# A change to a kernel

A Trainium2 kernel in Tile for eight cores. Each change is traced through the code before it is run; then its result is given, and at the end why.

## The inputs

From the reference program:

~~~python
kernel_name = 'mk_decoder_preln_d1_seqx_r4_1612eb'
~~~

The reference program's inputs, by name, type and shape, before any split over the cores:

~~~text
x: bfloat16 [16, 256, 512]
ctx_2048: bfloat16 [16, 256, 512]
L0_attn_Wq: bfloat16 [512, 512]
L0_attn_bq: bfloat16 [512]
L0_attn_Wk: bfloat16 [512, 512]
L0_attn_bk: bfloat16 [512]
L0_attn_Wv: bfloat16 [512, 512]
L0_attn_bv: bfloat16 [512]
L0_attn_Wo: bfloat16 [512, 512]
L0_attn_bo: bfloat16 [512]
L0_attn_slopes: bfloat16 [16]
L0_xattn_ssm_kernel: bfloat16 [32, 512]
L0_xattn_D: bfloat16 [32]
L0_ffn_router_gate: bfloat16 [8, 512]
L0_ffn_expert_gate_up: bfloat16 [8, 512, 512]
L0_ffn_expert_down: bfloat16 [8, 256, 512]
~~~

## The kernel

This version passes the check below.

~~~python
import numpy as np
import ml_dtypes
import concourse.bass as bass
from concourse import mybir
from concourse.replica_groups import get_cc_xor_peer_info
BF = mybir.dt.bfloat16
F32 = mybir.dt.float32
ALU = mybir.AluOpType
ACT = mybir.ActivationFunctionType
GROUPS = [list(range(8))]
EPS = 1e-5
def input_shard_spec():
    c = ("core_a", "core_b", "hbm")
    return {"x": (c, None, None), "ctx_2048": (c, None, None)}
def view(ap, off, dims):
    return bass.AP(ap.tensor, ap.offset + off, [list(ap.ap[0])] + [list(d) for d in dims])
def kernel(tc, ins, outs):
    nc = tc.nc
    out = outs[0]
    X = ins["x"][:, :, :].rearrange("b (h p) e -> p (b h) e", p=128)
    C = ins["ctx_2048"][:, :, :].rearrange("b (h p) e -> p (b h) e", p=128)
    j = np.arange(128)[:, None]
    x3 = np.arange(384)[None, :]
    const_np = np.concatenate([np.eye(128), -np.abs(j - x3 + 128)], axis=1).astype(ml_dtypes.bfloat16)
    const_d = nc.inline_tensor(const_np, name="const_ia")
    sel_np = np.zeros((8, 8, 128), np.float32)
    for e in range(8):
        sel_np[e, e, :] = 1.0
    sel_d = nc.inline_tensor(sel_np.reshape(8, 1024).astype(ml_dtypes.bfloat16), name="const_sel")
    kpad_d = nc.dram_tensor("kpad", [32, 640], BF)
    with tc.sbuf_pool(name="one", bufs=1) as one, \
         tc.sbuf_pool(name="s4", bufs=10) as s4, \
         tc.sbuf_pool(name="rot", bufs=2) as rot, \
         tc.sbuf_pool(name="small", bufs=1) as small, \
         tc.tile_pool(name="dr", bufs=1, space=bass.MemoryType.DRAM) as dr, \
         tc.psum_pool(name="psc", bufs=3) as psc, \
         tc.psum_pool(name="ptp", bufs=2) as ptp, \
         tc.psum_pool(name="pac", bufs=3) as pac:
        def t4(name):
            return s4.tile([128, 2112], BF, name=name, tag="s4k")
        def sc(name):
            return psc.tile([128, 512], F32, name=name, tag="sc")
        def acc(name):
            return pac.tile([128, 512], F32, name=name, tag="acc")
        def tp(name, dt=BF):
            return ptp.tile([128, 512], dt, name=name, tag="tp")
        xt = one.tile([128, 4, 512], BF, name="xt")
        nc.sync.dma_start(out=xt[:, 0:2, :], in_=X[:, 0:2, :])
        cst = one.tile([128, 512], BF, name="cst")
        nc.scalar.dma_start(out=cst[:], in_=const_d[:, :])
        kp = small.tile([32, 640], BF, name="kp")
        slp = small.tile([128, 16], BF, name="slp")
        nc.scalar.dma_start(out=slp[:], in_=ins["L0_attn_slopes"][:].partition_broadcast(128))
        nc.gpsimd.memset(kp[:, 0:128], 0.0)
        brow = small.tile([8, 128], BF, name="brow")
        nc.gpsimd.dma_start(out=brow[0:4, :], in_=ins["L0_attn_bq"][:].rearrange("(c p) -> c p", p=128))
        nc.gpsimd.dma_start(out=brow[4:8, :], in_=ins["L0_attn_bk"][:].rearrange("(c p) -> c p", p=128))
        ident = cst[:, 0:128]
        A = cst[:, 128:512]
        wn = {}
        def load_w(nm, eng):
            t = t4("wn" + nm)
            eng.dma_start(out=t[:, 0:2048].rearrange("p (c e) -> p c e", c=4),
                          in_=ins["L0_attn_W" + nm][:, :].rearrange("(c p) e -> p c e", p=128))
            wn[nm] = t[:, 0:2048].rearrange("p (c e) -> p c e", c=4)
        load_w("q", nc.scalar)
        load_w("k", nc.sync)
        load_w("v", nc.sync)
        bv = small.tile([128, 512], BF, name="bv")
        nc.scalar.dma_start(out=bv[:], in_=ins["L0_attn_bv"][:].partition_broadcast(128))
        nc.sync.dma_start(out=xt[:, 2:4, :], in_=X[:, 2:4, :])
        dcol = small.tile([32, 1], BF, name="dcol")
        nc.scalar.dma_start(out=kp[:, 128:640], in_=ins["L0_xattn_ssm_kernel"][:, :])
        nc.scalar.dma_start(out=dcol[:], in_=ins["L0_xattn_D"][:].rearrange("(p o) -> p o", o=1))
        ct = rot.tile([128, 4, 512], BF, name="ct", tag="ct", bufs=1)
        nc.sync.dma_start(out=ct[:], in_=C)
        rg = small.tile([8, 512], BF, name="rg")
        nc.scalar.dma_start(out=rg[:], in_=ins["L0_ffn_router_gate"][:, :])
        bo = small.tile([128, 512], BF, name="bo")
        nc.scalar.dma_start(out=bo[:], in_=ins["L0_attn_bo"][:].partition_broadcast(128))
        sel = small.tile([8, 8, 128], BF, name="sel")
        nc.scalar.dma_start(out=sel[:], in_=sel_d[:, :].rearrange("k (e m) -> k e m", e=8))
        mhalf = small.tile([128, 1], F32, name="mhalf")
        nc.vector.memset(mhalf[:], -0.5)
        slf = small.tile([128, 16], F32, name="slf")
        BI = one.tile([128, 16, 384], F32, name="BI")
        def ln_front(src, uid):
            st = rot.tile([128, 6], F32, name="st" + uid, tag="st", bufs=4)
            mv = rot.tile([128, 2], F32, name="mv" + uid, tag="mv", bufs=4)
            rs = rot.tile([128, 1], F32, name="rs" + uid, tag="rs", bufs=4)
            nc.vector.bn_stats(out=st[:], in_=src)
            nc.vector.bn_aggr(out=mv[:], in_=st[:])
            nc.vector.tensor_scalar_add(out=mv[:, 1:2], in0=mv[:, 1:2], scalar1=EPS)
            nc.gpsimd.tensor_tensor(out=rs[:], in0=mv[:, 1:2], in1=mhalf[:], op=ALU.pow)
            return mv, rs
        def ln_back(src, dst, stats):
            mv, rs = stats
            return nc.vector.tensor_scalar(out=dst, in0=src, scalar1=mv[:, 0:1], scalar2=rs[:],
                                           op0=ALU.subtract, op1=ALU.mult)
        def layernorm(src, dst, uid):
            return ln_back(src, dst, ln_front(src, uid))
        cnt = [0]
        def copy(dst, src):
            cnt[0] += 1
            if cnt[0] % 2:
                nc.vector.tensor_copy(out=dst, in_=src)
            else:
                nc.scalar.copy(out=dst, in_=src)
        def transpose4(srcs, name, pool=None):
            ps = tp(name) if pool is None else pool.tile([128, 512], BF, name=name, tag="acc")
            for k in range(4):
                nc.tensor.transpose(out=ps[:, k * 128:(k + 1) * 128], in_=srcs[k], identity=ident)
            return ps
        xT = t4("xT")[:, 0:2048].rearrange("p (c t) -> p c t", c=4)
        xb = one.tile([128, 4, 512], F32, name="xb")
        def ln1(b):
            ts = range(2 * b, 2 * b + 2)
            stats = [ln_front(xt[:, t, :], f"a{t}") for t in ts]
            for t in ts:
                xh = rot.tile([128, 512], BF, name="xh", tag="ln", bufs=3)
                ln_back(xt[:, t, :], xh[:], stats[t - 2 * b])
                ps = transpose4([xh[:, k * 128:(k + 1) * 128] for k in range(4)], "trx")
                copy(xT[:, :, t * 128:(t + 1) * 128], ps[:].rearrange("p (c t) -> p c t", c=4))
        wT = {}
        def make_wT(nm, fb):
            if fb == 0:
                wT[nm] = t4("wT" + nm)[:, 0:2048].rearrange("p (c t) -> p c t", c=4)
            ps = transpose4([wn[nm][:, fb, eb * 128:(eb + 1) * 128] for eb in range(4)], "trw", pac if nm in "kv" else None)
            copy(wT[nm][:, :, fb * 128:(fb + 1) * 128], ps[:].rearrange("p (c t) -> p c t", c=4))
        SC = 32.0 ** -0.5
        QT = t4("QT")[:, 0:2048].rearrange("p (c t) -> p c t", c=4)
        KT = t4("KT")[:, 0:2048].rearrange("p (c t) -> p c t", c=4)
        V = t4("V")[:, 0:2112].rearrange("p (t h d) -> p t h d", t=4, h=16)
        bcol = small.tile([128, 8], F32, name="bcol")
        rT = small.tile([128, 4, 8], BF, name="rT")
        def qk(b, fb):
            if b == 0:
                make_wT("q", fb)
                make_wT("k", fb)
            ps = sc("psqk")
            for k, nm in enumerate("qk"):
                for eb in range(4):
                    nc.tensor.matmul(ps[:, k * 256:(k + 1) * 256], lhsT=wT[nm][:, eb, fb * 128:(fb + 1) * 128],
                                     rhs=xT[:, eb, b * 256:(b + 1) * 256], start=(eb == 0), stop=(eb == 3))
            nc.vector.tensor_scalar(out=QT[:, fb, b * 256:(b + 1) * 256], in0=ps[:, 0:256], scalar1=bcol[:, fb:fb + 1],
                                    scalar2=SC, op0=ALU.add, op1=ALU.mult)
            nc.scalar.activation(out=KT[:, fb, b * 256:(b + 1) * 256], in_=ps[:, 256:512], func=ACT.Identity,
                                 bias=bcol[:, 4 + fb:5 + fb])
        def vproj(b):
            for t in range(2 * b, 2 * b + 2):
                ps = acc("psv")
                for eb in range(4):
                    nc.tensor.matmul(ps[:], lhsT=xT[:, eb, t * 128:(t + 1) * 128], rhs=wT["v"][:, eb, :],
                                     start=(eb == 0), stop=(eb == 3))
                nc.vector.tensor_add(out=V[:, t, :, 0:32], in0=ps[:].rearrange("p (h d) -> p h d", h=16),
                                     in1=bv[:].rearrange("p (h d) -> p h d", h=16))
        def bias_strip(h):
            if h % 2:
                nc.scalar.activation(out=BI[:, h, :], in_=A, func=ACT.Identity, scale=slf[:, h:h + 1])
            else:
                nc.vector.tensor_scalar(out=BI[:, h, :], in0=A, scalar1=slf[:, h:h + 1], scalar2=None, op0=ALU.mult)
        def to_ext(dst, ps, b, half):
            src = ps[:].rearrange("p (l h i) -> p l h i", l=4, h=16)
            d = dst[:, half * 16:(half + 1) * 16, :, b, :].rearrange("p h l i -> p l h i")
            copy(d[:, :, :, 0:8], src)
            nc.gpsimd.tensor_copy(out=d[:, :, :, 8:12], in_=d[:, :, :, 0:4])
        cx = one.tile([128, 32, 4, 2, 12], BF, name="cx")
        Y = one.tile([128, 32, 4, 2, 36], BF, name="Y")
        NCH = 8
        HC = 32 // NCH
        Ts = {}
        def load_T(b, ch):
            Ts[b, ch] = rot.tile([128, HC, 512], BF, name="T", tag="T", bufs=2)
            nc.sync.dma_start(out=Ts[b, ch][:], in_=bass.AP(kpad_d[:, :].tensor, ch * HC * 640 + 1,
                                                            [[1, 128], [640, HC], [1, 512]]))
        def context_steps(b):
            for t in range(2 * b, 2 * b + 2):
                cr = rot.tile([128, 512], BF, name="cr", tag="cr", bufs=2)
                nc.gpsimd.tensor_copy(out=cr[:], in_=view(ct[:, t, :], 511, [[-1, 512]]))
                ps = transpose4([cr[:, (3 - k) * 128:(4 - k) * 128] for k in range(4)], "trc")
                to_ext(cx, ps, t // 2, t % 2)
                yield 0.4
        def conv_steps(b, ch):
            T = Ts[b, ch]
            for hp in range(HC // 2):
                ps = acc("psy")
                h0 = ch * HC + 2 * hp
                for hh in range(2):
                    h = h0 + hh
                    kv = rot.tile([128, 4, 5, 8], BF, name="kv", tag="kv", bufs=4)
                    eng = nc.vector if h % 4 == 0 else nc.gpsimd
                    c = cx[:, h, :, b]
                    eng.tensor_mul(out=kv[:], in0=view(c, 0, [[24, 4], [0, 5], [1, 8]]),
                                   in1=view(c, 0, [[24, 4], [1, 5], [1, 8]]))
                    kvh = kv[:].rearrange("p m d i -> p m (d i)")
                    for d in range(4):
                        nc.tensor.matmul(ps[:, hh * 144 + d * 36:hh * 144 + 144],
                                         lhsT=T[:, 2 * hp + hh, d * 128:(d + 1) * 128],
                                         rhs=kvh[:, 0:4 - d, 0:36], start=(d == 0), stop=(d == 3))
                nc.scalar.copy(out=Y[:, h0:h0 + 2, :, b, :],
                               in_=ps[:, 0:288].rearrange("p (h l c) -> p h l c", h=2, l=4))
                yield 0.45
        Wgu = one.tile([128, 8, 4, 512], BF, name="Wgu")
        Wd = one.tile([128, 8, 2, 512], BF, name="Wd")
        def load_ffn():
            for e in range(8):
                nc.sync.dma_start(out=Wgu[:, e], in_=ins["L0_ffn_expert_gate_up"][e].rearrange("(c p) n -> p c n", p=128))
                nc.sync.dma_start(out=Wd[:, e], in_=ins["L0_ffn_expert_down"][e].rearrange("(c p) n -> p c n", p=128))
        qx = one.tile([128, 32, 4, 2, 12], BF, name="qx")
        w8 = small.tile([128, 4, 8], BF, name="w8")
        o = xt
        gat = dr.tile([4, 8, 128, 512], BF, name="gat")
        late = {}
        def late_tiles():
            late["ctxT"] = QT
            late["hsT"] = KT
        def attn_head(b, g, k, O):
            h = g * 4 + k
            r = k * 32
            ps = sc("pss")
            S = rot.tile([128, 2, 256], F32, name="S", tag="S", bufs=3)
            P = rot.tile([128, 2, 256], BF, name="P", tag="P", bufs=3)
            mn = rot.tile([128, 2], F32, name="mn", tag="mn", bufs=6)
            for ib in range(2):
                nc.tensor.matmul(ps[:, ib * 256:(ib + 1) * 256],
                                 lhsT=QT[r:r + 32, g, b * 256 + ib * 128: b * 256 + (ib + 1) * 128],
                                 rhs=KT[r:r + 32, g, b * 256:(b + 1) * 256], start=True, stop=True)
            for ib in range(2):
                nc.vector.tensor_tensor_reduce(out=S[:, ib, :], in0=ps[:, ib * 256:(ib + 1) * 256],
                                               in1=BI[:, h, 128 - 128 * ib:384 - 128 * ib], scale=-1.0, scalar=3.0e38,
                                               op0=ALU.add, op1=ALU.min, accum_out=mn[:, ib:ib + 1])
                nc.scalar.activation(out=P[:, ib, :], in_=S[:, ib, :], func=ACT.Exp, scale=-1.0, bias=mn[:, ib:ib + 1])
            pt = tp("ptr")
            for ib in range(2):
                for jb in range(2):
                    nc.tensor.transpose(out=pt[:, (ib * 2 + jb) * 128:(ib * 2 + jb + 1) * 128],
                                        in_=P[:, ib, jb * 128:(jb + 1) * 128], identity=ident)
            PT = rot.tile([128, 4, 128], BF, name="PT", tag="PT", bufs=3)
            copy(PT[:].rearrange("p a b -> p (a b)"), pt[:])
            for ib in range(2):
                for jb in range(2):
                    nc.tensor.matmul(O[:, (ib * 4 + k) * 33:(ib * 4 + k + 1) * 33], lhsT=PT[:, ib * 2 + jb, :],
                                     rhs=V[:, b * 2 + jb, h, :], start=(jb == 0), stop=(jb == 1))
        def attn_steps(b):
            for g in range(4):
                O = acc("O")
                for k in range(4):
                    if b == 0 and g < 3:
                        bias_strip(4 * g + 4 + k)
                    attn_head(b, g, k, O)
                    yield 1.0
                attn_end(b, g, O)
                yield 0.3
        def attn_end(b, g, O):
            o3 = O[:, 0:264].rearrange("p (h d) -> p h d", h=8)
            rec = rot.tile([128, 8], F32, name="rec", tag="rec", bufs=4)
            nc.vector.reciprocal(out=rec[:], in_=o3[:, :, 32])
            cth = rot.tile([128, 256], BF, name="cth", tag="cth", bufs=3)
            nc.vector.tensor_mul(out=cth[:].rearrange("p (h d) -> p h d", h=8), in0=o3[:, :, 0:32],
                                 in1=view(rec[:], 0, [[1, 8], [0, 32]]))
            pst = tp("trctx")
            for ib in range(2):
                nc.tensor.transpose(out=pst[:, ib * 128:(ib + 1) * 128], in_=cth[:, ib * 128:(ib + 1) * 128], identity=ident)
            copy(late["ctxT"][:, g, b * 256:(b + 1) * 256], pst[:, 0:256])
        def post_steps(b):
            for ib in range(2):
                t = b * 2 + ib
                ps = acc("pso")
                for eb in range(4):
                    nc.tensor.matmul(ps[:], lhsT=late["ctxT"][:, eb, t * 128:(t + 1) * 128], rhs=wT["o"][:, eb, :],
                                     start=(eb == 0), stop=(eb == 3))
                nc.vector.tensor_add(out=xb[:, t, :], in0=ps[:], in1=xb[:, t, :])
                q = rot.tile([128, 512], BF, name="q", tag="ln", bufs=3)
                layernorm(xb[:, t, :], q[:], f"b{t}")
                yield 1.1
                pst = transpose4([q[:, k * 128:(k + 1) * 128] for k in range(4)], "trq")
                to_ext(qx, pst, b, ib)
                yield 0.4
        def xattn_steps(t):
                b, half = t // 2, t % 2
                PR = [t4(f"PR{n}")[:, 0:2048].rearrange("p (t l h i) -> p t h l i", t=4, l=4, i=8) for n in range(2)]
                Yb = Y[:, half * 16:(half + 1) * 16, :, b, :]
                qb = qx[:, half * 16:(half + 1) * 16, :, b, :]
                for d in range(1, 4):
                    nc.vector.tensor_mul(out=PR[0][:, d - 1], in0=Yb[:, :, :, 8 * d:8 * d + 8], in1=qb[:, :, :, d:d + 8])
                for i in (0, 4):
                    nc.vector.tensor_mul(out=PR[0][:, 3, :, :, i:i + 4], in0=Yb[:, :, :, 32:36], in1=qb[:, :, :, 4 - i:8 - i])
                nc.vector.tensor_mul(out=PR[1][:, 0], in0=Yb[:, :, :, 0:8], in1=qb[:, :, :, 0:8])
                for d in range(1, 4):
                    nc.vector.tensor_mul(out=PR[1][:, d, :, :, d:8], in0=Yb[:, :, :, 8 * d:8 * d + 8 - d],
                                         in1=qb[:, :, :, 0:8 - d])
                    nc.vector.tensor_mul(out=PR[1][:, d, :, :, 0:d], in0=Yb[:, :, :, 8 * d + 8 - d:8 * d + 8],
                                         in1=qb[:, :, :, 8 - d:8])
                yield 2.0
                ps = acc("psx")
                for lb in range(4):
                    for k in range(8):
                        lt = PR[k // 4][:, k % 4, :, lb, :].rearrange("p h i -> p (h i)")
                        nc.tensor.matmul(ps[:, lb * 128:(lb + 1) * 128], lhsT=lt, rhs=ident,
                                         start=(k == 0), stop=(k == 7))
                nc.vector.tensor_add(out=xb[:, t, :], in0=ps[:], in1=xb[:, t, :])
                hs = rot.tile([128, 512], BF, name="hs", tag="ln", bufs=3)
                layernorm(xb[:, t, :], hs[:], f"c{t}")
                yield 2.5
                pst = transpose4([hs[:, k * 128:(k + 1) * 128] for k in range(4)], "trh")
                copy(late["hsT"][:, :, t * 128:(t + 1) * 128], pst[:].rearrange("p (c t) -> p c t", c=4))
                psl = tp("psl", F32)
                for fb in range(4):
                    nc.tensor.matmul(psl[:, 0:8], lhsT=late["hsT"][:, fb, t * 128:(t + 1) * 128], rhs=rT[:, fb, :],
                                     start=(fb == 0), stop=(fb == 3))
                lg = rot.tile([128, 8], F32, name="lg", tag="lg", bufs=4)
                nc.vector.tensor_copy(out=lg[:], in_=psl[:, 0:8])
                m8 = rot.tile([128, 8], F32, name="m8", tag="m8", bufs=4)
                nc.vector.max(out=m8[:], in_=lg[:])
                dd = rot.tile([128, 4], F32, name="dd", tag="dd", bufs=4)
                nc.vector.tensor_sub(out=dd[:, 0:1], in0=m8[:, 0:1], in1=m8[:, 1:2])
                nc.scalar.activation(out=dd[:, 1:2], in_=dd[:, 0:1], func=ACT.Tanh, scale=0.5)
                nc.vector.tensor_scalar(out=dd[:, 2:3], in0=dd[:, 1:2], scalar1=-0.5, scalar2=0.5, op0=ALU.mult, op1=ALU.add)
                g1 = rot.tile([128, 8], F32, name="g1", tag="g1", bufs=4)
                g2 = rot.tile([128, 8], F32, name="g2", tag="g2", bufs=4)
                nc.vector.tensor_scalar(out=g1[:], in0=lg[:], scalar1=m8[:, 1:2], scalar2=dd[:, 2:3], op0=ALU.is_ge, op1=ALU.mult)
                nc.vector.tensor_scalar(out=g2[:], in0=lg[:], scalar1=m8[:, 0:1], scalar2=dd[:, 1:2], op0=ALU.is_ge, op1=ALU.mult)
                nc.vector.tensor_add(out=w8[:, t, :], in0=g1[:], in1=g2[:])
                yield 0.8
        def moe_steps(t, tanh):
            psw = tp("psw")
            nc.tensor.transpose(out=psw[0:8, 0:128], in_=w8[:, t, :], identity=ident)
            wT8 = rot.tile([8, 128], BF, name="wT8", tag="wT8", bufs=2)
            nc.vector.tensor_copy(out=wT8[:], in_=psw[0:8, 0:128])
            wb = rot.tile([128, 8, 128], BF, name="wb", tag="wb", bufs=2)
            for e4 in range(2):
                ps = tp("psb", F32)
                for k in range(4):
                    nc.tensor.matmul(ps[:, k * 128:(k + 1) * 128], lhsT=sel[:, 4 * e4 + k, :], rhs=wT8[:], start=True, stop=True)
                nc.scalar.mul(out=wb[:, 4 * e4:4 * e4 + 4, :], in_=ps[:].rearrange("p (e t) -> p e t", e=4), mul=0.5 if tanh else 1.0)
            yield 0.6
            ac = acc("acc")
            for e in range(8):
                ps = sc("psg")
                for gu in range(2):
                    for blk in range(2):
                        for fb in range(4):
                            nc.tensor.matmul(ps[:, (gu * 2 + blk) * 128:(gu * 2 + blk + 1) * 128],
                                             lhsT=Wgu[:, e, fb, blk * 256 + gu: blk * 256 + 256: 2],
                                             rhs=late["hsT"][:, fb, t * 128:(t + 1) * 128],
                                             start=(fb == 0), stop=(fb == 3))
                sg = rot.tile([128, 256], BF, name="sg", tag="sg", bufs=3)
                if tanh:
                    th = rot.tile([128, 256], F32, name="th", tag="th", bufs=2)
                    nc.scalar.activation(out=th[:], in_=ps[:, 0:256], func=ACT.Tanh, scale=0.5)
                    nc.vector.scalar_tensor_tensor(out=sg[:], in0=th[:], scalar=1.0, in1=ps[:, 0:256],
                                                   op0=ALU.add, op1=ALU.mult)
                else:
                    nc.scalar.activation(out=sg[:], in_=ps[:, 0:256], func=ACT.Silu)
                sw = rot.tile([128, 256], BF, name="sw", tag="sw", bufs=3)
                nc.gpsimd.tensor_mul(out=sw[:].rearrange("p (k t) -> p k t", k=2), in0=sg[:].rearrange("p (k t) -> p k t", k=2),
                                     in1=view(wb[:, e, :], 0, [[0, 2], [1, 128]]))
                h = rot.tile([128, 256], BF, name="h", tag="h", bufs=3)
                nc.vector.tensor_mul(out=h[:], in0=ps[:, 256:512], in1=sw[:])
                for blk in range(2):
                    nc.tensor.matmul(ac[:], lhsT=h[:, blk * 128:(blk + 1) * 128], rhs=Wd[:, e, blk, :],
                                     start=(e == 0 and blk == 0), stop=(e == 7 and blk == 1))
                yield 1.7
            nc.vector.tensor_add(out=o[:, t, :], in0=ac[:], in1=xb[:, t, :])
            send_out(cc, t)
            yield 0.1
        def send_out(cc, t):
            b, ib = t // 2, t % 2
            rows = slice(ib * 128, ib * 128 + 128)
            for arm in tc.SwitchCoreId([mybir.EngineType.Pool, mybir.EngineType.SP]):
                r = arm.logical % 8
                if r == 0:
                    cc.wait_entry_barrier(synchronizes=[])
                    n = 0
                    for k in range(1, 8):
                        n += bin(get_cc_xor_peer_info(arm.logical + k, k, node_id_4=arm.node_id_4).peer_dma_mask).count("1")
                    cc.wait_inc(cc.sems[t], n, acquire=[gat[t]])
                    for k in range(1, 8):
                        nc.sync.dma_start(out=out[2 * k + b, rows, :], in_=gat[t, k])
                else:
                    peer = get_cc_xor_peer_info(arm.logical, r, node_id_4=arm.node_id_4)
                    cc.remote_dma(gat[t, r], o[:, t, :], remote_sem=cc.sems[t], pid=peer.peer_pid,
                                  routing_id=peer.peer_routing_id, dma_engine_mask=peer.peer_dma_mask)
            nc.scalar.dma_start(out=out[b, rows, :], in_=o[:, t, :])
        def qkv1_steps():
            ln1(1)
            yield 1.0
            for fb in range(4):
                qk(1, fb)
                yield 1.1
            vproj(1)
            yield 2.0
            for t in range(4):
                nc.gpsimd.tensor_add(out=xb[:, t, :], in0=xt[:, t, :], in1=bo[:])
            for fb in range(4):
                make_wT("o", fb)
                yield 0.3
        def ctx_steps(b):
            for ch in range(2):
                load_T(b, ch)
            yield from context_steps(b)
            for ch in range(NCH):
                if ch >= 2:
                    load_T(b, ch)
                yield from conv_steps(b, ch)
        def chain(*gens):
            for g in gens:
                yield from g
        def merge(*streams):
            live = [[start, 0.0, total, length, start, g] for g, start, length, total in streams]
            while live:
                live.sort(key=lambda v: v[0])
                v = live[0]
                try:
                    v[1] += next(v[5])
                    v[0] = v[4] + v[3] * v[1] / v[2]
                except StopIteration:
                    live.remove(v)
        with tc.collective(replica_groups=GROUPS, shared_outs=[gat[:]], sems=4) as cc:
            warm = small.tile([128, 1], F32, name="warm")
            nc.scalar.activation(out=warm[:], in_=mhalf[:], func=ACT.Exp)
            ET = mybir.EngineType
            with tc.manual_schedule(engines={ET.DVE, ET.Pool, ET.Activation}):
                ln1(0)
                nc.gpsimd.tensor_copy(out=slf[:], in_=slp[:])
                nc.gpsimd.memset(V[:, :, :, 32:33], 1.0)
                psb = tp("psb0")
                nc.tensor.transpose(out=psb[:, 0:8], in_=brow[:], identity=ident[0:8, 0:8])
                nc.vector.tensor_copy(out=bcol[:], in_=psb[:, 0:8])
                for g in range(4):
                    qk(0, g)
                    make_wT("v", g)
                    bias_strip(g)
                vproj(0)
                nc.vector.tensor_add(out=kp[:, 128:129], in0=kp[:, 128:129], in1=dcol[:])
                nc.sync.dma_start(out=kpad_d[:, :], in_=kp[:])
            psr = tp("psr0")
            for k in range(4):
                nc.tensor.transpose(out=psr[:, 8 * k:8 + 8 * k], in_=rg[:, k * 128:(k + 1) * 128], identity=ident[0:8, 0:8])
            nc.vector.tensor_copy(out=rT[:].rearrange("p a b -> p (a b)"), in_=psr[:, 0:32])
            load_w("o", nc.sync)
            late_tiles()
            load_ffn()
            merge((attn_steps(0), 0, 17, 17.2), (chain(qkv1_steps(), ctx_steps(0)), 0.5, 17, 17))
            merge((chain(post_steps(0), xattn_steps(0), xattn_steps(1)), 0, 18, 13.6),
                  (attn_steps(1), 0, 30, 17.2),
                  (chain(post_steps(1), xattn_steps(2), xattn_steps(3)), 31, 28, 13.6),
                  (ctx_steps(1), 0, 24, 8),
                  (moe_steps(0, True), 17, 19, 14.4), (moe_steps(1, True), 36, 16, 14.4),
                  (moe_steps(2, False), 52, 14, 14.4), (moe_steps(3, False), 66, 14, 14.4))
~~~

## The check

Each version is built for the chip and then run in the instruction-level simulator with its race detector on. The run must end, and the outputs must be finite and agree with the reference within bounds. A version can fail by a data race, a semaphore race, a deadlock, NaN or inf, wrong values, a read of memory that it has not written, or a refusal by the build. The simulator fills memory that was never written with NaN and refuses most reads of bytes that still belong to an earlier tile. Tile gives a tile its slot at its first write; tiles of one tag take their slots in the order in which the code first writes them, while other ready work may be reordered; a deadlock over slots is found when the kernel is built.

## Change 1, to the kernel above

~~~diff
--- before.py
+++ after.py
@@ -122,7 +122,9 @@
                 ps = transpose4([xh[:, k * 128:(k + 1) * 128] for k in range(4)], "trx")
                 copy(xT[:, :, t * 128:(t + 1) * 128], ps[:].rearrange("p (c t) -> p c t", c=4))
         wT = {}
+        made = set()
         def make_wT(nm, fb):
+            made.add((nm, fb))
             if fb == 0:
                 wT[nm] = t4("wT" + nm)[:, 0:2048].rearrange("p (c t) -> p c t", c=4)
             ps = transpose4([wn[nm][:, fb, eb * 128:(eb + 1) * 128] for eb in range(4)], "trw", pac if nm in "kv" else None)
@@ -134,9 +136,9 @@
         bcol = small.tile([128, 8], F32, name="bcol")
         rT = small.tile([128, 4, 8], BF, name="rT")
         def qk(b, fb):
-            if b == 0:
-                make_wT("q", fb)
-                make_wT("k", fb)
+            for nm in "qk":
+                if (nm, fb) not in made:
+                    make_wT(nm, fb)
             ps = sc("psqk")
             for k, nm in enumerate("qk"):
                 for eb in range(4):
@@ -218,7 +220,7 @@
             h = g * 4 + k
             r = k * 32
             ps = sc("pss")
-            S = rot.tile([128, 2, 256], F32, name="S", tag="S", bufs=3)
+            S = ps[:].rearrange("p (a b) -> p a b", a=2)
             P = rot.tile([128, 2, 256], BF, name="P", tag="P", bufs=3)
             mn = rot.tile([128, 2], F32, name="mn", tag="mn", bufs=6)
             for ib in range(2):
@@ -243,6 +245,9 @@
                                      rhs=V[:, b * 2 + jb, h, :], start=(jb == 0), stop=(jb == 1))
         def attn_steps(b):
             for g in range(4):
+                if b == 0 and g < 3:
+                    qk(0, g + 1)
+                    yield 1.0
                 O = acc("O")
                 for k in range(4):
                     if b == 0 and g < 3:
@@ -417,21 +422,37 @@
                 except StopIteration:
                     live.remove(v)
         with tc.collective(replica_groups=GROUPS, shared_outs=[gat[:]], sems=4) as cc:
+            ET = mybir.EngineType
+            zz = small.tile([128, 512], BF, name="zz")
             warm = small.tile([128, 1], F32, name="warm")
-            nc.scalar.activation(out=warm[:], in_=mhalf[:], func=ACT.Exp)
-            ET = mybir.EngineType
-            with tc.manual_schedule(engines={ET.DVE, ET.Pool, ET.Activation}):
-                ln1(0)
-                nc.gpsimd.tensor_copy(out=slf[:], in_=slp[:])
-                nc.gpsimd.memset(V[:, :, :, 32:33], 1.0)
+            with tc.manual_schedule(engines={ET.DVE, ET.Pool, ET.Activation, ET.PE}):
+                nc.vector.memset(zz[:], 0.0)
+                nc.scalar.activation(out=warm[:], in_=mhalf[:], func=ACT.Exp)
+                pz = sc("pz")
+                for k in range(11):
+                    nc.tensor.matmul(pz[:], lhsT=zz[:, 0:128], rhs=zz[:], start=(k == 0), stop=(k == 10))
+                stats = [ln_front(xt[:, t, :], f"a{t}") for t in range(2)]
+                xh = [rot.tile([128, 512], BF, name="xh", tag="ln", bufs=3) for t in range(2)]
+                for t in range(2):
+                    ln_back(xt[:, t, :], xh[t][:], stats[t])
+                make_wT("q", 0)
+                for t in range(2):
+                    ps = transpose4([xh[t][:, k * 128:(k + 1) * 128] for k in range(4)], "trx")
+                    copy(xT[:, :, t * 128:(t + 1) * 128], ps[:].rearrange("p (c t) -> p c t", c=4))
+                make_wT("k", 0)
                 psb = tp("psb0")
                 nc.tensor.transpose(out=psb[:, 0:8], in_=brow[:], identity=ident[0:8, 0:8])
                 nc.vector.tensor_copy(out=bcol[:], in_=psb[:, 0:8])
+                make_wT("v", 0)
+                make_wT("v", 1)
+                qk(0, 0)
+                make_wT("v", 2)
+                make_wT("v", 3)
+                nc.gpsimd.tensor_copy(out=slf[:], in_=slp[:])
+                nc.gpsimd.memset(V[:, :, :, 32:33], 1.0)
+                vproj(0)
                 for g in range(4):
-                    qk(0, g)
-                    make_wT("v", g)
                     bias_strip(g)
-                vproj(0)
                 nc.vector.tensor_add(out=kp[:, 128:129], in0=kp[:, 128:129], in1=dcol[:])
                 nc.sync.dma_start(out=kpad_d[:, :], in_=kp[:])
             psr = tp("psr0")
@@ -441,7 +462,7 @@
             load_w("o", nc.sync)
             late_tiles()
             load_ffn()
-            merge((attn_steps(0), 0, 17, 17.2), (chain(qkv1_steps(), ctx_steps(0)), 0.5, 17, 17))
+            merge((attn_steps(0), 0, 20, 20.2), (chain(qkv1_steps(), ctx_steps(0)), 4, 17, 17))
             merge((chain(post_steps(0), xattn_steps(0), xattn_steps(1)), 0, 18, 13.6),
                   (attn_steps(1), 0, 30, 17.2),
                   (chain(post_steps(1), xattn_steps(2), xattn_steps(3)), 31, 28, 13.6),
~~~

### Trace

1. Hunks in order.
- `made = set()`, and `made.add((nm, fb))` in `make_wT`: Python bookkeeping.
- `qk` builds q and k weight blocks when missing from `made`, not only at `b == 0`. Tags "tp", "acc" and "s4k".
- `S` becomes a [128, 2, 256] F32 view of `ps` (tag "sc", one 2 KiB bank); the SBUF tag "S" (3 slots) disappears.
- `attn_steps(0)` calls `qk(0, g + 1)` before `O` for g = 0, 1, 2.
- The opening block: `ET` is defined earlier, `zz` (128 x 512 BF) and `pz` (tag "sc") are new, PE joins the manual engines, `ln1(0)` is written inline, only `qk(0, 0)` remains, the four v blocks and `vproj(0)` are reordered, and `bias_strip` 0..3 comes after `vproj(0)`.
- The first merge has new pacing: attention 20/20.2, and the second stream starts at 4.

2. Is every weight block made before use? In the block, `make_wT("q", 0)` and `make_wT("k", 0)` enter (q,0) and (k,0), so `qk(0, 0)` makes nothing. It reads `wT[nm][:, eb, 0:128]`, which is exactly what the fb = 0 copies wrote. fb = 0 also creates `wT[nm]`, so a later fb finds the name. `attn_steps(0)` g = 0 emits `qk(0, 1)`, g = 1 emits `qk(0, 2)`, g = 2 emits `qk(0, 3)`; g = 3 emits none. If the second stream reached `qk(1, fb)` first, it would make the block and record it, and the other call would skip. Either text order writes before reading.

3. Do the heads find QT and KT? `attn_head(0, 0, k, O)` reads QT[r:r+32, 0, 0:256], written in `qk(0, 0)`. Head group 1 reads block 1, emitted one group earlier; group 3 reads block 3, emitted at the start of g = 2. `late["ctxT"]` is QT: `attn_end(0, g)` writes QT[:, g, 0:256], after the four heads of g and never over block g+1. `hsT` is KT, written only in the second merge, after all of `attn_steps(0)`; there the `chain` puts xattn after `post_steps`, and attention 1 reads KT columns 256:512 while xattn 0 and 1 write 0:256. These ranges are disjoint.

4. The inlined layernorm. `stats` uses uids a0 and a1, two slots of four in st, mv and rs. `xh` holds two of the three "ln" slots; both are read by their transposes, then freed. `copy(xT[:, :, t*128...])` for t = 0, 1 fills columns 0:256, all that `qk(0, ...)` and `vproj(0)` read. Columns 256:512 still come from `ln1(1)`, before `qk(1, 0)`.

5. `vproj(0)` reads `wT["v"][:, eb, :]`, all four column blocks: `make_wT("v", 0..3)` precede it. `bv` arrives by DMA. V column 32 is memset before it, and is read only by heads. `bcol` is written before `qk(0, 0)`; `slf` before the strips. Strips 0..3 serve group 0, and heads of group g emit strips 4g+4+k for the next group. Complete.

6. The s4k slots: can a tenth-plus tile starve? First writes: wnq, wnk, wnv by DMA, then wTq, xT, wTk, wTv, QT, KT, V. That is 10 for `bufs=10`. The eleventh is wno in `load_w("o", nc.sync)`. Before the change wnq and wnk were finished by then; now their last reads are in `qk(0, 3)`, emitted later in the merge. wnv, however, is finished by `make_wT("v", 3)` inside the block, so a slot comes free. Even were wno to take wnq's slot, the PE transposes that release it need only wnq, `ident` and a "tp" slot, nothing from the sync queue behind wno. The twelfth, wTo, is first written after `qk(1, 3)`, whose presence implies all q and k blocks were emitted; wnq and wnk then free. The PR tiles come in the second merge, when xT, wTq, wTk, wTv, wno are also finished. No cycle.

7. PSUM rotation. PE is now in program order in the block. "sc": pz, then psqk; pz has no reader, so it ends with its eleventh matmul. "tp": trw q0, trx, trx, psb0, each drained by a copy already emitted next. "acc": k0, v0, v1, v2, v3, each drained by its own copy, then psv, psv, each drained by its own `tensor_add`. No tile is held across a need for another of its tag, and DVE, ACT and Pool follow the same text order, so each wait points backwards. In the merge, `qk(0, g + 1)` takes "acc" for k blocks before `O` is first written, so no head needs an "acc" tile while its own `O` is held.

8. `pz` operands: lhsT zz[:, 0:128], rhs zz[:] of 512 columns, output 512 F32 = one bank, start on k = 0 only. `zz` is memset on VectorE first. `warm` reads `mhalf`, memset before the block. Legal and written.

9. `S` on PSUM: is the in-place form legal? `tensor_tensor_reduce` has `in0` in PSUM, `in1=BI` in SBUF, out F32 in PSUM. The Trainium skill's PSUM page permits VectorE 4-byte writes there and at most one PSUM tensor input; both hold. Input and output are the same addresses, element for element, so no partial overlap; a PSUM operand also excludes the two-port mode that page on VectorE warns of. `mn` stays in SBUF. ScalarE may read PSUM.

10. Does a bank collision arise? VectorE's reduce for ib = 1 and the Exp for ib = 0 share one bank × quadrant, which the Trainium skill's PSUM page says collides even on disjoint columns. Both go through one tile `ps`, and the dependency tracker serializes any same-bank pair of two engines within a tensor. The cost is time. The slot is released only after the second Exp reads it, since `S` is a view of the same tile.

11. Written bits: each score matmul has start=True, stop=True and K=32; nothing accumulates across the VectorE write. The next user of the bank also begins with start=True (psqk, pss, psg). The VectorE write leaves the bits alone, which therefore matters to no one.

12. Values: `S` remains F32, so Exp sees the same numbers. `copy` alternation shifts engines only; both can make every such copy. SBUF loses 6 KiB of "S" and gains 1 KiB.

13. Weighing: the riskiest new access is the PSUM `S`, closed by same-bank serialization and legal F32 operands; next the wno slot, closed by wnv's last read inside the block. No fault was followed to a failure; the forecast is that the version passes.

Verdict before the run: it passes the check (chance of passing: 85 in 100).

### Result

The version passed the check.

## Why change 1 passed

A near version read memory that it had not written, or went out of bounds:

~~~text
concourse.bass_interp.WorkerFailure: Worker process crashed during simulation: 1 (exit code 1), 2 (exit code 1), 3 (exit code 1), 4 (exit code 1), 5 (exit code 1), 6 (exit code 1), 7 (exit code 1), 8 (exit code 1)
Worker 1 raised RuntimeError: Attempt to read data for sbuf tensor wTq_205 (id: 46) accessed memory that's uninitialized
(The other workers' errors are in this exception's `raised`, and on stderr.)
~~~

From that version to this one:

~~~diff
--- before.py
+++ after.py
@@ -123,5 +123,7 @@
                 copy(xT[:, :, t * 128:(t + 1) * 128], ps[:].rearrange("p (c t) -> p c t", c=4))
         wT = {}
+        made = set()
         def make_wT(nm, fb):
+            made.add((nm, fb))
             if fb == 0:
                 wT[nm] = t4("wT" + nm)[:, 0:2048].rearrange("p (c t) -> p c t", c=4)
@@ -134,8 +136,8 @@
         bcol = small.tile([128, 8], F32, name="bcol")
         rT = small.tile([128, 4, 8], BF, name="rT")
-        def qk(b, fb, w=True):
-            if b == 0 and w:
-                make_wT("q", fb)
-                make_wT("k", fb)
+        def qk(b, fb):
+            for nm in "qk":
+                if (nm, fb) not in made:
+                    make_wT(nm, fb)
             ps = sc("psqk")
             for k, nm in enumerate("qk"):
@@ -444,5 +446,5 @@
                 make_wT("v", 0)
                 make_wT("v", 1)
-                qk(0, 0, False)
+                qk(0, 0)
                 make_wT("v", 2)
                 make_wT("v", 3)
~~~

The easiest place to break is the emission order of the two streams in the first merge. `merge` places a step at start + length × done / total.

In `attn_steps(0)` each of groups 0 to 2 yields 1.0 + 4 × 1.0 + 0.3 = 5.3. So `qk(0, 1)` falls at 0, `qk(0, 2)` at 20 × 5.3 / 20.2 ≈ 5.25 and `qk(0, 3)` at 20 × 10.6 / 20.2 ≈ 10.5. The second stream starts at 4: `ln1(1)` at 4, then `qk(1, 0)` at 5.0, `qk(1, 1)` at 6.1, `qk(1, 2)` at 7.2 and `qk(1, 3)` at 8.3. Hence `qk(1, 3)` is emitted before `qk(0, 3)`.

The line `if (nm, fb) not in made:` makes that order safe: `qk(1, 3)` builds both blocks 3 itself, and `qk(0, 3)` later skips them.

The near version's `qk` built weights only under `if b == 0 and w:`, so `qk(1, 3)` read block 3 of `wTq` before any write. That fits its message, `wTq_205` "accessed memory that's uninitialized"; the message names no block, but block 3 is the only one read before its write is emitted, since blocks 1 and 2 are made at 0 and 5.25, ahead of `qk(1, 1)` and `qk(1, 2)`. The rule comes from the message and the check: most reads of unwritten bytes are refused, this one among them.

The in-place `S` holds by the trace's reasons: F32 PSUM writes, one PSUM input, same-bank accesses serialized by Tile.

On a chip. No chip run of this version is shown, and a pass in the simulator leaves that open.

The trace in hindsight. The forecast was right. Step 2 decided it, but only conditionally: "If the second stream reached `qk(1, fb)` first". The pacing was never computed; for fb = 3 it does come first, at 8.3 against about 10.5. Step 13 then ranked other places as riskiest.

Step 6 is false in "now their last reads are in `qk(0, 3)`": the last reads of wnq and wnk are in `qk(1, 3)`.

Step 7 is false in "`qk(0, g + 1)` takes "acc" for k blocks before `O` is first written": k block 3 is made by `qk(1, 3)` while group 1's `O` is held, which closes at about 10.2. One of three "acc" slots is then held by `O`, leaving two.

The pass settles the s4k and "acc" slot doubts: a deadlock over slots is found when the kernel is built.

To carry over. When one-time preparation moves into one of several interleaved generators, compute the merge positions to see which consumer is emitted first, and check that preparation is keyed on what has been made rather than on one stream's index.
